# A change to a kernel

A Trainium2 kernel in raw Bass. Each change is traced through the code before it is run; then its result is given, and at the end why.

## The inputs

The reference program's inputs, by name, type and shape:

~~~text
L0_attn_hidden_states: float32 [1, 2048, 512]
L0_attn_w_in: float32 [1284, 512]
L0_attn_conv_w: float32 [768, 4]
L0_attn_conv_b: float32 [768]
L0_attn_A_log: float32 [4]
L0_attn_D: float32 [4]
L0_attn_dt_bias: float32 [4]
L0_attn_w_out: float32 [512, 512]
L0_attn_ln1_w: float32 [512]
L0_attn_ln2_w: float32 [512]
L0_attn_gate_w: float32 [1792, 512]
L0_attn_up_w: float32 [1792, 512]
L0_attn_down_w: float32 [512, 1792]
L0_ffn_qweight: int32 [512, 512]
L0_ffn_scales: float32 [512, 8]
L0_ffn_zeros: float32 [512, 8]
L0_ffn_lora_A: float32 [16, 512]
L0_ffn_lora_B: float32 [512, 16]
L0_ffn_bias: float32 [512]
~~~

## The kernel

This version passes the check below. Parts that the changes do not touch are left out, as marked.

~~~python
import itertools
from contextlib import ExitStack
import concourse.bass as bass
from concourse import mybir
ALU = mybir.AluOpType
ACT = mybir.ActivationFunctionType
F32 = mybir.dt.float32
F16 = mybir.dt.float16
BF16 = mybir.dt.bfloat16
I32 = mybir.dt.int32
AX_X = mybir.AxisListType.X
P = 128
EPS = 1e-5
ACT_SCALE = 2.0 ** 9
DOWN = ACT_SCALE ** -2
GATED_SCALE = 2.0 ** -48
W_TOP = 12
# ... lines 18 to 23 left out
def build(nc, x_in, w_in_t, conv_w, conv_b, a_log, d_skip, dt_bias, w_out_t, ln1_w, ln2_w,
          gate_t, up_t, down_t, q_t, scales_t, zeros_t, lora_a, lora_b_t, bias, out):
    T, DM = x_in.shape
    KB = DM // P
    NPROJ = w_in_t.shape[1]
    H = a_log.shape[1]
# ... lines 30 to 36 left out
    ST = 512
    NS = T // ST
    CH = ST // P
    NCH = T // P
    PAIR = 2 * P
    NP = INTER // PAIR
# ... lines 43 to 46 left out
    with ctx:
        def sb(name, shape, dt=F32):
            return ctx.enter_context(nc.sbuf_tensor(name, shape, dt))
        def sem(name):
# ... lines 51 to 57 stand in the diff
        h2 = sb("h2", [P, 2, KB, T], F16)
        h2T = [h2[:, p, :, :] for p in range(2)]
        n_row = (CB + ZB) * ST
        stage = sb("stage", [P, n_row])
        raw = sb("raw", [P, KB * NPROJ])
        raw_in = raw[:, :].rearrange("p (k n) -> p k n", k=KB)
        xbc, szs = ([t[:, b * ST:(b + n) * ST].rearrange("p (b t) -> p b t", b=n) for t in (stage, raw)]
# ... lines 65 to 71 stand in the diff
        nT = [n_T[:, 2 * s * KB * P:2 * (s + 1) * KB * P].rearrange("p (a k t) -> p a k t", a=2, k=KB) for s in range(2)]
        x_t = sb("x_t", [P, CH, DM])
        x_half = x_t[:, :, :].rearrange("p j n -> p (j n)").bitcast(F16)
# ... lines 75 to 78 left out
        n1 = sb("n1", [P, DM])
        n0_p, hn_p, h2n_p = (sb(name, [P, 2, DM], F16) for name in ("n0_p", "hn_p", "h2n_p"))
        x2 = sb("x2", [P, 2, DM])
        junk = sb("junk", [P, DM], BF16)
# ... lines 83 to 87 left out
        S = sb("S", [P, 2, H, P])
        ecs = sb("ecs", [P, 2, H, P])
        xds = sb("xds", [P, 2, H, P])
# ... lines 91 to 114 left out
        u3, c22, th_s = [[t[:, n, :, :].rearrange(flat4) for n in range(2)] for t in (S, ecs, xds)]
        p1s = h2n_p[:, :, :].rearrange("p a n -> p (a n)").bitcast(F32)
# ... lines 117 to 122 stand in the diff
        NPC = 3
# ... lines 124 to 159 left out
        d_ih = sb("d_ih", [P, 1])
        mx3 = sb("mx3", [P, 3])
        mxa3 = sb("mxa3", [P, 3])
        pw3 = sb("pw3", [P, 3])
# ... lines 164 to 170 left out
        d_tmp = sb("d_tmp", [P, 1])
        d_d = sb("d_d", [P, 3])
        st6 = sb("st6", [P, 2, 6])
        mv0, mvC = (sb(name, [P, NCH, 3]) for name in ("mv0", "mvC"))
        mv1 = sb("mv1", [P, NCH, 4])
        r0, rC = (sb(name, [P, NCH]) for name in ("r0", "rC"))
        b0, bC = (sb(name, [P, NCH]) for name in ("b0", "bC"))
        r1 = sb("r1", [P, NCH, 2])
        b1 = sb("b1", [P, NCH, 2])
        ssq = sb("ssq", [P, NCH])
        ms = sb("ms", [P, NCH])
        r2 = sb("r2", [P, NCH])
        NT = CH * H
        dt = sb("dt", [P, 2, NT])
        dA = sb("dA", [P, 3, 2 * NT])
        a_neg = sb("a_neg", [P, H])
        a_all = sb("a_all", [P, NT])
# ... lines 188 to 193 stand in the diff
        W_IN_PIECES = (slice(DI, DI + 2 * P), slice(DI + 2 * P, NPROJ), slice(0, DI))
        W_BANKS = ((4, 5), (6, 7))
        B_MAX = 6
        MAX_AT = (0, 2 * P)
# ... lines 198 to 203 stand in the diff
            return ORDERS[min(p, 1)]
# ... lines 205 to 208 left out
        def bank(b):
            return PS[:, b, :]
        def heads(b):
            return PS[:, b, :].rearrange("p (h q) -> p h q", h=H)
        def chunk_of(t, c):
            return t[:, bass.ds(c, 1), :].rearrange("p o n -> p (o n)")
# ... lines 215 to 218 left out
        s_win = [sem(f"s_win{k}") for k in range(KB)]; s_wout = sem("s_wout"); s_raw = sem("s_raw")
# ... lines 220 to 222 left out
        s_xb = [sem(f"s_xb{k}") for k in range(2)]
        s_cT = [sem(f"s_cT{k}") for k in range(NC)]
        e_const = sem("e_const"); e_parts = sem("e_parts")
# ... lines 226 to 235 stand in the diff
            sem(n) for n in "e_tapx e_taps e_tanh e_xbc e_tanh_z e_sz e_dt_mm e_spx e_dw e_cv".split())
        e_sp_neg, e_sp_exp, e_dA, e_cs_col, e_xB_tr, e_xB_T, e_cs, e_gap = (
            sem(n) for n in "e_sp_neg e_sp_exp e_dA e_cs_col e_xB_tr e_xB_T e_cs e_gap".split())
        e_Ld, e_wv, e_ecs, e_G, e_S, e_SD, e_cs_cut, e_cs_b = (
# ... lines 240 to 257 stand in the diff
        turn = itertools.cycle((B_P[2], B_P[0], B_P[1]))
        def put(key, done, b=None):
            b = next(turn) if b is None else b
            PLAN[key] = b, freed[b]
            freed[b] = done
        def put_proj(i, q):
            put(("proj", i, q), (e_conv, i * CB + q + 1) if q < CB else (e_sz, i * ZB + q - CB + 1))
# ... lines 265 to 269 left out
        for c in range(NCH):
            i, j = divmod(c, CH)
            if c + 2 * CH < NCH:
# ... lines 273 to 287 stand in the diff
        NU = (NP - 1) * 4
# ... lines 289 to 339 left out
        def _(sp_):
# ... lines 341 to 357 left out
            load_x(2, 2)
# ... lines 359 to 369 stand in the diff
                cols = bass.ds(p * PAIR, PAIR)
                if p > 1:
                    sp_.wait_ge(e_w_gu1d, p * 2 - 1)
# ... lines 373 to 387 left out
            def t2(c):
                sp_.wait_ge(e_h2_lo, c + 1)
                sp_.wait_ge(e_proj, (c // CH + 1) * NPL)
                across(tokens_of(h2, c), h2n_p[:, :, :], s_h2T)
# ... lines 392 to 410 left out
            for c in range(NCH):
# ... lines 412 to 414 left out
# ... lines 415 to 425 stand in the diff
            def c_t(c):
                sp_.wait_ge(e_cn_lo, c + 1)
# ... lines 428 to 440 left out
        def _(po):
            n_self = [0]
            def chain(ins):
                n_self[0] += 1
                ins.then_inc(e_pool, 1)
                po.wait_ge(e_pool, n_self[0])
            def rsqrt(dst, src):
                return po.tensor_tensor(dst, src, mhalf[:, 0:src.shape[-1]], ALU.pow)
            def shift(dst, r, mean):
# ... lines 450 to 457 stand in the diff
                if c >= 2:
                    po.wait_ge(*biased(c - 2))
# ... lines 460 to 467 stand in the diff
# ... lines 468 to 470 left out
                po.tensor_tensor(xbc[s][:, 2:CB, cols], xbc[s][:, 2:CB, cols], ecs[:, j % 2, :, :], ALU.mult).then_inc(e_Cdec, 1)
            def scan_d(c, j):
                po.wait_ge(e_S, c + 1)
# ... lines 474 to 483 stand in the diff
            rows = sel_rows[0:R_LORA, :].rearrange("p (k r) -> p k r", k=KB)
            po.memset(sel_rows[32:64, :], 0.0).then_inc(e_szero, 1)
            chain(po.memset(rows, float(RANK)))
            chain(po.affine_select(out=rows, in_=rows, compare_op=ALU.is_ge, fill=0.0,
                                   base=0, pattern=[[P, KB], [1, P]], channel_multiplier=-GROUP))
            chain(po.affine_select(out=rows, in_=rows, compare_op=ALU.is_ge, fill=0.0,
                                   base=GROUP - 1, pattern=[[-P, KB], [-1, P]], channel_multiplier=GROUP))
# ... lines 491 to 496 stand in the diff
            po.sem_inc(e_tab, 1)
# ... lines 498 to 539 left out
# ... lines 540 to 545 stand in the diff
# ... lines 546 to 551 left out
# ... lines 552 to 558 stand in the diff
                for n in T_EARLY.get(c, ()):
# ... lines 560 to 566 stand in the diff
            def t_op(q, n):
                t1, t3, t2_, t4 = (t_sum(q, r_) for r_ in range(4))
                def whole(dst, low, odd):
                    chain(po.tensor_tensor(dst, t_part(q, 0, low, odd), t_part(q, 1, low, odd), ALU.add))
                if n == 0:
                    po.wait_ge(s_h2T, T_SEEN[q] * 16)
                    if q == 0:
                        po.wait_ge(e_hn_lo, NCH)
                        po.wait_ge(s_n0T, (NCH - NF) * 16)
                        po.wait_ge(s_hT, (NCH - CH) * 16)
                    t_ready(q, T1)
                    whole(t1, 0, 0)
                elif n == 1:
                    t_ready(q, T3)
                    whole(t3, 0, 1)
                elif n == 2:
                    po.tensor_tensor(t1, t3, t1, ALU.subtract).then_inc(e_T, 1)
                elif n == 3:
                    t_ready(q, T2)
                    whole(t2_, 1, 1)
                elif n == 4:
                    po.wait_ge(e_T, 4 * q + 1)
                    po.tensor_tensor(t3, t2_, t3, ALU.subtract).then_inc(e_T, 1)
                elif n == 5:
                    po.wait_ge(e_T, 4 * q + 2)
                    po.tensor_tensor(t2_, t2_, t1, ALU.subtract).then_inc(e_T, 1)
                elif n == 6:
                    t_ready(q, T4)
                    whole(t4, 1, 0)
                else:
                    po.wait_ge(e_T, 4 * q + 3)
                    po.tensor_tensor(t4, t2_, t4, ALU.subtract).then_inc(e_T, 1)
# ... lines 599 to 611 left out
            def x_add(d):
# ... lines 613 to 620 left out
# ... lines 621 to 627 stand in the diff
                t_op(3, n)
            def unit(m):
# ... lines 630 to 633 left out
                if p + 1 < NP and n == 2:
# ... lines 635 to 642 stand in the diff
                po.tensor_tensor(chunk_of(xs, c), chunk_of(xs, c), hb[:, :], ALU.add).then_inc(e_c_bias, 1)
            for m in range(NU - 1):
# ... lines 645 to 659 left out
        def _(ac):
# ... lines 661 to 689 left out
            def hi2(c, j):
                ac.wait_ge(e_rms2, c + 1)
                if c > 0:
                    ac.wait_ge(s_h2T, c * 16)
                ac.activation(h2n_p[:, 0, :], x2[:, j % 2, :], ACT.Copy, scale=r2[:, c:c + 1]).then_inc(e_h2_hi, 1)
            def renorm(c):
                if c > 0:
                    ac.wait_ge(e_x2, c)
                ac.activation(n1[:, :], chunk_of(xs, c), ACT.Identity, scale=r1[:, c, 0:1], bias=b1[:, c, 0:1]).then_inc(e_n1, 1)
# ... lines 699 to 704 stand in the diff
# ... lines 705 to 805 left out
            def step(c):
# ... lines 807 to 813 left out
                if c > 0 and i_late < NS:
# ... lines 815 to 831 stand in the diff
                    hi1(a, a % CH)
                if c + 1 < NCH:
# ... lines 834 to 840 stand in the diff
                    if j != 2:
                        slot_a(i + 1, SLOTS[j][0])
# ... lines 843 to 845 left out
# ... lines 846 to 852 stand in the diff
# ... lines 853 to 855 left out
# ... lines 856 to 861 stand in the diff
                    ac.activation(w_ffn[0][:, k, :], wf[:, k, :], ACT.Copy, scale=sw[:, 0:1]).then_inc(e_fhi, 1)
# ... lines 863 to 871 left out
# ... lines 872 to 877 stand in the diff
# ... lines 878 to 995 left out
            def hi_s(m, ab):
                p, x, u = UNITS[m]
                i = 2 * u + ab
                ac.wait_ge(e_gated, 2 * NS + 2 * m + ab + 1)
                if p == 1 and x == 0:
                    ac.wait_ge(e_wo, NCH)
                elif x == 0:
                    ac.wait_ge(*tile_down(p - 2, i))
                else:
                    ac.wait_ge(*tile_down(p - 1, i))
                ac.activation(m_of(p, x)[:, 0, i, :], (c22 if ab else u3)[m % 2], ACT.Copy).then_inc(e_gated_hi, 1)
# ... lines 1007 to 1022 left out
            def gate_a(p, n):
                if n == 0:
                    ac.wait_ge(e_xbc, NS * CB)
                    ac.wait_ge(e_sz, NS * ZB)
                ac.wait_ge(e_gu, n + 1)
                ac.wait_ge(e_descale, 1)
                ac.activation(gt[:, n % 2, :], bank(gu_bank(p, n, 0)), ACT.Tanh, scale=dgh[:, 0:1]).then_inc(e_tanh_g, 1)
            def gate_b(p, n):
                k = order_of(p)[n]
                ac.wait_ge(e_gated, n + 1)
                ac.activation(m_of(p, k // NS)[:, 0, k % NS, :], gp[:, n % 2, :], ACT.Copy).then_inc(e_gated_hi, 1)
# ... lines 1034 to 1042 stand in the diff
            gate_b(0, EARLY_GU + 1)
# ... lines 1044 to 1096 left out
            def c_hi(c, k):
# ... lines 1098 to 1102 left out
                for dst in (c_n[k], c_np[k][:, 0, :]):
                    last = ac.activation(dst, chunk_of(xs, c), ACT.Identity, scale=rC[:, c:c + 1], bias=bC[:, c:c + 1])
# ... lines 1105 to 1112 stand in the diff
        @block.vector
        def _(ve):
            n_self = [0]
            def chain(ins):
                n_self[0] += 1
                ins.then_inc(e_dve, 1)
                ve.wait_ge(e_dve, n_self[0])
            def link(ins, s, count):
                ins.then_inc(s, 1)
                ve.wait_ge(s, count)
# ... lines 1123 to 1130 left out
            def power_of_two(pw_, sw_, top, link_):
                link_(ve.tensor_scalar(top, top, TINY, None, ALU.max))
# ... lines 1133 to 1141 stand in the diff
                else:
# ... lines 1143 to 1149 stand in the diff
                ve.scalar_tensor_tensor(w_rows[0:NG, :], zt[0:NG, :], -1.0, sc[0:NG, :], ALU.mult, ALU.mult).then_inc(e_zs, 1)
# ... lines 1151 to 1192 left out
            def w_in_lo(n):
                ve.wait_ge(e_whi, n + 1)
                piece = W_IN_PIECES[n]
                for k in range(KB):
                    last = ve.scalar_tensor_tensor(w_in[1][:, k, piece], raw_in[:, k, piece], lsw[:, k:k + 1], w_in[0][:, k, piece],
# ... lines 1198 to 1207 left out
            def lo2(c):
                ve.wait_ge(e_h2_hi, c + 1)
                ve.scalar_tensor_tensor(h2n_p[:, 1, :], x2[:, c % 2, :], r2[:, c:c + 1], h2n_p[:, 0, :],
                                        ALU.mult, ALU.subtract).then_inc(e_h2_lo, 1)
            def x1_stats(c, j, b):
                ve.wait_ge(e_ffn, c + 1)
# ... lines 1214 to 1220 stand in the diff
                if k == 0:
# ... lines 1222 to 1237 left out
            def scan1(c, j):
# ... lines 1239 to 1243 left out
                for h in range(H):
# ... lines 1245 to 1257 stand in the diff
                ve.wait_ge(e_ecs, c + 1)
                for h in range(H):
                    last = ve.scalar_tensor_tensor(state[:, h, :], state[:, h, :], ecs[:, s, h, P - 1:P], heads(B_SS)[:, h, :],
                                                   ALU.mult, ALU.add)
                last.then_inc(e_state, 1)
            def residual2(c, j):
                ve.wait_ge(e_n1, c + 1)
# ... lines 1265 to 1271 stand in the diff
                base = (i * CB + b - NPC) * 2
                for k in range(NTAP - 1):
                    if k > 0:
                        ve.wait_ge(e_tapx, base + k)
                    ins = ve.scalar_tensor_tensor(xbc[i % 2][:, b, :], pre[:, w, k:k + ST], cw[:, b, k:k + 1], xbc[i % 2][:, b, :],
# ... lines 1277 to 1417 left out
            def prologue():
# ... lines 1419 to 1424 left out
                lo0(6, 2)
# ... lines 1426 to 1431 stand in the diff
                for k in range(4):
                    cut_decay(0, k)
                taps(0, 3)
# ... lines 1435 to 1440 stand in the diff
# ... lines 1441 to 1446 left out
# ... lines 1447 to 1457 stand in the diff
                late = ()
                if c > 0:
                    i_late = (c - 1) // CH + 1
# ... lines 1461 to 1469 stand in the diff
# ... lines 1470 to 1476 left out
# ... lines 1477 to 1482 stand in the diff
                    lo0(a + 1, (a + 1) % CH)
                if a < NCH and not gate_mid:
# ... lines 1485 to 1498 stand in the diff
                    bound_g(1, 1)
# ... lines 1500 to 1514 left out
                if c == 2 * CH + 1:
# ... lines 1516 to 1523 stand in the diff
                        softplus(i + 1, 0)
                        softplus(i + 1, 1)
# ... lines 1526 to 1533 stand in the diff
                    slot_b(i + 1, SLOTS[j][0])
# ... lines 1535 to 1541 left out
                if c == 3 * CH + 2:
                    t_los(1, 0, 1, 2, 3)
                if c == 3 * CH + 3:
                    bound_row(1)
            prep0(0, 0)
            zero_rows()
# ... lines 1548 to 1574 left out
            x1_stats(5, 1, B_P[1])
            prep0(6, 2)
# ... lines 1577 to 1583 stand in the diff
# ... lines 1584 to 1589 left out
            def gate_lo(p, n):
# ... lines 1591 to 1593 left out
                ve.tensor_tensor(lo_, gp[:, n % 2, :], hi, ALU.subtract).then_inc(e_gated_lo, 1)
# ... lines 1595 to 1601 stand in the diff
                    ve.wait_ge(e_down, c + 1)
                    ve.scalar_tensor_tensor(xs[:, c, :], bank(4 + t), d_d[:, 0:1], xs[:, c, :], ALU.mult, ALU.add).then_inc(e_acc, 1)
# ... lines 1604 to 1682 left out
            def tail(t):
                ve.wait_ge(e_down, 2 * CH + t + 1)
                ve.wait_ge(*added(DOWNS.index((NP - 2, t))))
                link(ve.scalar_tensor_tensor(chunk_of(xs, t), bank(tail_bank(t)), d_d[:, (NP - 1) % 3:(NP - 1) % 3 + 1], chunk_of(xs, t), ALU.mult, ALU.add),
# ... lines 1687 to 1693 stand in the diff
            def c_out(c, k):
                ve.wait_ge(e_cffn, c + 1)
                ve.wait_ge(e_c_bias, c + 1)
# ... lines 1697 to 1707 stand in the diff
# ... lines 1708 to 1735 left out
        def _(pe):
            def product(out_, lhs, rhs, n_k, first=True, last=True):
                todo = [(k, a, b) for k in range(n_k) for a, b in PARTS]
                for n, (k, a, b) in enumerate(todo):
                    ins = pe.matmul(out_, lhs(a, b, k), rhs(a, b, k), start=first and n == 0, stop=last and n == len(todo) - 1)
                return ins
# ... lines 1742 to 1836 left out
            def s2_inner(c, j):
                s = j % 2
                pe.wait_ge(e_xds, c + 1)
                if c > 0:
                    pe.wait_ge(e_state, c)
# ... lines 1842 to 1855 stand in the diff
# ... lines 1856 to 1879 left out
            def bound_turn(p):
                pe.wait_ge(e_max, 2 + p + 1)
                if p < 2:
                    pe.wait_ge(*PLAN["mx", p][1])
                elif p == 2:
                    pe.wait_ge(e_acc, 2 * CH)
                else:
                    pe.wait_ge(e_wscale, p)
                b = PLAN["mx", p][0] if p < 2 else B_MX
                pe.transpose(PS[0:3, b, 0:P], mx3[:, :], ident[:, :]).then_inc(e_maxT, 1)
            def bound_spread(p):
                b = PLAN["mx", p][0] if p < 2 else B_MX
                pe.wait_ge(e_max1, 2 + p + 1)
                pe.matmul(PS[:, b, P:P + 3], ones3[:, :], mdg[:, :], start=True, stop=True).then_inc(e_all, 1)
            def step(c):
# ... lines 1895 to 1904 left out
# ... lines 1905 to 1910 stand in the diff
# ... lines 1911 to 1913 left out
                else:
# ... lines 1915 to 1928 stand in the diff
            def first_t0(c):
                pe.wait_ge(e_n0_hi, c + 1)
# ... lines 1931 to 1979 left out
            def gate_up(p, n):
# ... lines 1981 to 1991 left out
                elif n == EARLY_GU:
                    pe.wait_ge(e_gated, EARLY_GU)
# ... lines 1994 to 2001 stand in the diff
# ... lines 2002 to 2009 left out
            def down(i):
                for t in range(CH):
                    n = i * CH + t
                    if n - (CH - 1) > 0:
                        pe.wait_ge(e_acc, n - (CH - 1))
                    if n == CH - 1:
# ... lines 2016 to 2021 stand in the diff
# ... lines 2022 to 2154 left out
~~~

## The check

Each version is built for the chip and then run in the instruction-level simulator with its race detector on. The run must end, and the outputs must be finite and agree with the reference within bounds. A version can fail by a data race, a semaphore race, a deadlock, NaN or inf, wrong values, a read of memory that it has not written, or a refusal by the build. The simulator fills memory that was never written with NaN and refuses most reads of bytes that still belong to an earlier tile.

## Change 1, to the kernel above

~~~diff
--- before.py
+++ after.py
@@ -51,7 +51,7 @@
             return ctx.enter_context(nc.semaphore(name))
         w_ffn = [sb(f"w_ffn{p}", [P, KB, DM], F16) for p in range(2)]
         w_in = [sb(f"w_in{p}", [P, KB, NPROJ], F16) for p in range(2)]
-        w_out = sb("w_out", [P, H, DM])
+        w_out = sb("w_out", [P, 2, H, DM], F16)
         raw_gu = sb("raw_gu", [P, 2, KB, PAIR])
         raw_d = sb("raw_d", [P, 2, DM])
         xs = sb("xs", [P, NCH, DM])
@@ -65,7 +65,7 @@
                     for b, n in ((0, CB), (CB, ZB)))
         def gated_home(t):
             return t.bitcast(F16).rearrange("p (a i t) -> p a i t", a=2, i=NS)
-        homes = [gated_home(t) for t in (stage[:, 0:2048], stage[:, 2048:4096], w_out[:, :, :].rearrange("p h n -> p (h n)"))]
+        homes = [gated_home(t) for t in (stage[:, 0:2048], stage[:, 2048:4096], w_out[:, :, :, :].rearrange("p a h n -> p (a h n)").bitcast(F32))]
         def m_of(p, x):
             return homes[(2 * p + x) % 3]
         n_T = sb("n_T", [P, 2 * 2 * KB * P], F16)
@@ -117,6 +117,7 @@
         d_tmps = [x2[:, 0, :], x2[:, 1, :], n0[:, :]]
         early = h2[:, :, :, :].rearrange("p a k t -> p (a k) t").bitcast(F32)
         q_raw = early.bitcast(I32)[:, 0:KB, DM:2 * DM]
+        wo_raw = early[:, 0:H, DM:2 * DM]
         wf = early[:, KB:2 * KB, DM:2 * DM]
         NG = zeros_t.shape[0]
         NF = CH + 2
@@ -188,6 +189,13 @@
         ncs = sb("ncs", [P, 2, NT])
         sp = sb("sp", [P, 6, NT])
         wv = sb("wv", [P, 2, H])
+        y_hl = sb("y_hl", [P, 2, H, P], F16)
+        over = sb("over", [P, 1])
+        halves = sb("halves", [P, 2])
+        ssy = sb("ssy", [P, NCH])
+        y_m = sb("y_m", [P, NCH, 2])
+        y_s = sb("y_s", [P, NCH, 2])
+        wo_s = sb("wo_s", [P, 4])
         PS = ctx.enter_context(nc.psum_tensor("PS", [P, 8, 512], F32))
         B_P = (0, 1, 2)
         B_TA, B_TB, B_G, B_CS, B_YT, B_SS = range(2, 8)
@@ -198,6 +206,8 @@
         SLOTS = ((0, 1, 2), (3, 4), (5, 6, 7), (8, 9))
         NPL = CB + ZB
         DT_AT, COL_AT, ROW_AT = 2 * P, 2 * P + 32, 3 * P
+        SUM_AT = COL_AT + CH * H
+        Y_TOP, Y_TINY = 14, 2.0 ** -100
         ORDERS = ((0, 1, 2, 4, 5, 6, 3, 7), tuple(range(2 * NS)))
         EARLY_GU = 4
         def order_of(p):
@@ -226,10 +236,10 @@
         e_max = sem("e_max"); e_maxT = sem("e_maxT"); e_max1 = sem("e_max1"); e_all = sem("e_all"); e_wsum = sem("e_wsum"); e_scale = sem("e_scale"); e_whi = sem("e_whi"); e_wlo = sem("e_wlo"); e_small = sem("e_small"); e_fhi = sem("e_fhi"); e_flo = sem("e_flo")
         e_tab = sem("e_tab"); e_zero = sem("e_zero"); e_wzero = sem("e_wzero"); e_szero = sem("e_szero"); e_zs = sem("e_zs")
         e_aexp = sem("e_aexp"); e_wf = sem("e_wf"); e_dve = sem("e_dve"); e_pool = sem("e_pool")
-        e_x_bn, e_x_var, e_x_rstd, e_x_scale, e_n0_hi, e_n0_lo, e_n0_tr = (
-            sem(n) for n in "e_x_bn e_x_var e_x_rstd e_x_scale e_n0_hi e_n0_lo e_n0_tr".split())
-        e_n0T, e_ffn, e_x1, e_x1_bn, e_x1_var, e_rms1, e_hn_scale = (
-            sem(n) for n in "e_n0T e_ffn e_x1 e_x1_bn e_x1_var e_rms1 e_hn_scale".split())
+        e_x_var, e_x_scale, e_n0_hi, e_n0_lo, e_n0_tr = (
+            sem(n) for n in "e_x_var e_x_scale e_n0_hi e_n0_lo e_n0_tr".split())
+        e_n0T, e_ffn, e_x1, e_x1_var, e_hn_scale = (
+            sem(n) for n in "e_n0T e_ffn e_x1 e_x1_var e_hn_scale".split())
         e_hn_hi, e_hn_lo, e_proj, e_conv, e_hist = (
             sem(n) for n in "e_hn_hi e_hn_lo e_proj e_conv e_hist".split())
         e_tapx, e_taps, e_tanh, e_xbc, e_tanh_z, e_sz, e_dt_mm, e_spx, e_dw, e_cv = (
@@ -240,18 +250,20 @@
             sem(n) for n in "e_Ld e_wv e_ecs e_G e_S e_SD e_cs_cut e_cs_b".split())
         e_Cdec, e_xds, e_Y, e_y, e_dstate, e_state, e_n1, e_wo = (
             sem(n) for n in "e_Cdec e_xds e_Y e_y e_dstate e_state e_n1 e_wo".split())
-        e_x2, e_ssq, e_ms, e_rms2, e_h2_hi, e_h2_lo = (
-            sem(n) for n in "e_x2 e_ssq e_ms e_rms2 e_h2_hi e_h2_lo".split())
+        e_ysum, e_yall, e_ym, e_yscale, e_yhi, e_ylo = (
+            sem(n) for n in "e_ysum e_yall e_ym e_yscale e_yhi e_ylo".split())
+        e_x2, e_ssq, e_rms2, e_h2_hi, e_h2_lo = (
+            sem(n) for n in "e_x2 e_ssq e_rms2 e_h2_hi e_h2_lo".split())
         e_h2T, e_ncs, e_gu, e_tanh_g, e_silu_g, e_gated, e_gated_hi = (
             sem(n) for n in "e_h2T e_ncs e_gu e_tanh_g e_silu_g e_gated e_gated_hi".split())
         e_T, e_thi, e_tlo, e_norm, e_sadd, e_add, e_dn, e_ev, e_p1, = (
             sem(n) for n in "e_T e_thi e_tlo e_norm e_sadd e_add e_dn e_ev e_p1 ".split())
         e_gated_lo, e_down, e_acc, e_w_gu0, e_w_gu1d, e_w_hi, e_fold, e_mk = (
             sem(n) for n in "e_gated_lo e_down e_acc e_w_gu0 e_w_gu1d e_w_hi e_fold e_mk".split())
-        e_scx, e_wscale, e_dsx, e_descale, e_c_var, e_c_rstd, e_c_scale = (
-            sem(n) for n in "e_scx e_wscale e_dsx e_descale e_c_var e_c_rstd e_c_scale".split())
-        e_cn_hi, e_cn_lo, e_cffn, e_c_bias, e_out, e_c_bn = (
-            sem(n) for n in "e_cn_hi e_cn_lo e_cffn e_c_bias e_out e_c_bn".split())
+        e_scx, e_wscale, e_descale, e_c_var, e_c_scale = (
+            sem(n) for n in "e_scx e_wscale e_descale e_c_var e_c_scale".split())
+        e_cn_hi, e_cn_lo, e_cffn, e_c_bias, e_out, = (
+            sem(n) for n in "e_cn_hi e_cn_lo e_cffn e_c_bias e_out".split())
         W_HI_G = [4 * p - 1 for p in range(NP)]
         PLAN = {}
         freed = {B_P[0]: (e_x1, NF - 1), B_P[1]: (e_x1, NF), B_P[2]: (e_n0T, NF)}
@@ -273,15 +285,15 @@
                 put(("f", c + 2 * CH), (e_x1, c + 2 * CH + 1))
             if c == 2 * CH + 2:
                 put(("mx", 0), (e_scx, 1))
+            if c > 0:
+                put(("w", c - 1), (e_x2, c), None if i + 1 < NS else B_P[2])
             if i + 1 < NS:
-                put_proj(i + 1, SLOTS[j][0])
+                for q in SLOTS[j]:
+                    put_proj(i + 1, q)
             else:
                 put(("gu", j, 0), (e_gated, j + 1), B_P[0])
                 put(("gu", j, 1), (e_gated, j + 1), B_P[1])
-            put(("w", c), (e_x2, c + 1), None if i + 1 < NS else B_P[2])
-            if i + 1 < NS:
-                for q in SLOTS[j][1:]:
-                    put_proj(i + 1, q)
+        PLAN["w", NCH - 1] = B_CS, (e_gap, NCH)
         PLAN["mx", 1] = B_SS, (e_state, NCH)
         def gu_bank(p, n, g):
             return PLAN["gu", n, g][0] if p == 0 and n < EARLY_GU else 2 * (n % 2) + g
@@ -359,11 +371,12 @@
             load_x(3, 3)
             for k in range(KB):
                 sp_.dma_start(raw_in[:, k, :], w_in_v[:, k, :]).then_inc(s_win[k], 16)
-            sp_.dma_start(w_out[:, :, :], w_out_t.rearrange("(h p) n -> p h n", p=P)).then_inc(s_wout, 16)
             sp_.dma_start(cb[:, :], conv_b).then_inc(s_small, 16)
             sp_.dma_start(dsk[:, :], d_skip.broadcast_to([P, H])).then_inc(s_small, 16)
             sp_.dma_start(dtb[:, :], dt_bias.broadcast_to([P, H])).then_inc(s_small, 16)
             sp_.dma_start(ln2[:, :], ln2_w).then_inc(s_small, 16)
+            sp_.wait_ge(e_wf, KB)
+            sp_.dma_start(wo_raw, w_out_t.rearrange("(h p) n -> p h n", p=P)).then_inc(s_wout, 16)
             gate_v = gate_t.rearrange("(k p) f -> p k f", p=P)
             up_v = up_t.rearrange("(k p) f -> p k f", p=P)
             def load_pair(p):
@@ -415,11 +428,12 @@
                 if c == 3 * CH + 1:
                     sp_.wait_ge(e_w_gu1d, 2)
                     load_pair(1)
-                if c > 0:
-                    t2(c - 1)
+                if c > 1:
+                    t2(c - 2)
                 if a < NCH:
                     t1(a)
                     next_x(a)
+            t2(NCH - 2)
             t2(NCH - 1)
             for p in range(2, NP):
                 load_pair(p)
@@ -450,8 +464,7 @@
                 return po.tensor_scalar(dst, r, mean, -1.0, ALU.mult, ALU.mult)
             def ln0(c, j):
                 po.wait_ge(e_x_var, c + 1)
-                rsqrt(r0[:, c:c + 1], mv0[:, c, 2:3]).then_inc(e_x_rstd, 1)
-                po.wait_ge(e_x_rstd, c + 1)
+                chain(rsqrt(r0[:, c:c + 1], mv0[:, c, 2:3]))
                 shift(b0[:, c:c + 1], r0[:, c:c + 1], mv0[:, c, 0:1]).then_inc(e_x_scale, 1)
             def xb(c, j):
                 po.wait_ge(e_n0_hi, c + 1)
@@ -460,8 +473,7 @@
                 po.dma_start(x_t[:, j, :], hb[:, :], accum_op=ALU.add).then_inc(s_xb[c % 2], 16)
             def ln1_chain(c, j):
                 po.wait_ge(e_x1_var, c + 1)
-                rsqrt(r1[:, c, :], mv1[:, c, 2:4]).then_inc(e_rms1, 1)
-                po.wait_ge(e_rms1, c + 1)
+                chain(rsqrt(r1[:, c, :], mv1[:, c, 2:4]))
                 shift(b1[:, c, :], r1[:, c, :], mv1[:, c, 0:1]).then_inc(e_hn_scale, 1)
             def scan_c(c, j):
                 cols = slice(j * P, (j + 1) * P)
@@ -474,10 +486,12 @@
                 chain(po.affine_select(out=S[:, j % 2, :, :], in_=S[:, j % 2, :, :], compare_op=ALU.is_ge, fill=0.0,
                                        base=0, pattern=[[0, H], [1, P]], channel_multiplier=-1))
                 po.tensor_tensor(S[:, j % 2, :, :], S[:, j % 2, :, :], d_diag[:, :, :], ALU.add).then_inc(e_SD, 1)
+            def y_scale(c):
+                po.wait_ge(e_ym, c + 2)
+                po.tensor_tensor(y_s[:, c, :], y_m[:, c, :], halves[:, :], ALU.pow).then_inc(e_yscale, 1)
             def rms2(c, j):
                 po.wait_ge(e_ssq, c + 1)
-                po.tensor_scalar(ms[:, c:c + 1], ssq[:, c:c + 1], DOWN / DM, EPS * DOWN, ALU.mult, ALU.add).then_inc(e_ms, 1)
-                po.wait_ge(e_ms, c + 1)
+                chain(po.tensor_scalar(ms[:, c:c + 1], ssq[:, c:c + 1], DOWN / DM, EPS * DOWN, ALU.mult, ALU.add))
                 rsqrt(r2[:, c:c + 1], ms[:, c:c + 1]).then_inc(e_rms2, 1)
                 po.wait_ge(e_x2, c + 1)
                 po.dma_start(chunk_of(xs, c), x2[:, j % 2, :], accum_op=ALU.add).then_inc(s_acc[c % 2], 16)
@@ -491,6 +505,9 @@
             po.sem_inc(e_tab, 1)
             chain(po.memset(mhalf[:, :], -0.5))
             chain(po.memset(ones3[:, :], 1.0))
+            chain(po.memset(over[:, :], 2.0 ** (-2 * Y_TOP)))
+            chain(po.memset(halves[:, 0:1], -0.5))
+            chain(po.memset(halves[:, 1:2], 0.5))
             chain(po.memset(ident[:, :], 0.0))
             chain(po.affine_select(out=ident[:, :], in_=ident[:, :], compare_op=ALU.not_equal, fill=1.0,
                                    base=0, pattern=[[-1, P]], channel_multiplier=1))
@@ -540,6 +557,8 @@
             scan_d(0, 0)
             def step(c):
                 a = c + 2 * CH
+                if c > 0:
+                    y_scale(c - 1)
                 if a < NCH:
                     ln1_chain(a, a % CH)
                 if c + 1 < NCH:
@@ -552,7 +571,8 @@
                 early_sums = c in (3 * CH, 3 * CH + 1)
                 if early_sums:
                     sums(c)
-                rms2(c, c % CH)
+                if c > 0:
+                    rms2(c - 1, (c - 1) % CH)
                 if not early_sums:
                     sums(c)
             def sums(c):
@@ -560,7 +580,7 @@
                     t_op(n // N_TOP, n % N_TOP)
             N_TOP = 8
             T_EARLY = {2 * CH + 2: range(0, 4), 2 * CH + 3: range(4, 8), 3 * CH: range(8, 12),
-                       3 * CH + 1: range(12, 16), 3 * CH + 2: range(16, 20)}
+                       3 * CH + 1: range(12, 16)}
             def t_ready(q, r_):
                 if q > 0:
                     po.wait_ge(e_tlo, 4 * (q - 1) + r_ + 1)
@@ -621,7 +641,11 @@
                 po.dma_start(chunk_of(xs, c), d_tmps[d % 3], accum_op=ALU.add).then_inc(s_acc[d % 3], 16)
             for c in range(NCH):
                 step(c)
-            for n in range(4, N_TOP):
+            y_scale(NCH - 1)
+            for n in range(2):
+                t_op(2, n)
+            rms2(NCH - 1, CH - 1)
+            for n in range(2, N_TOP):
                 t_op(2, n)
             s_adds(1)
             for n in range(N_TOP):
@@ -635,8 +659,7 @@
                     s_adds(p + 1)
             def c_norm(c, k):
                 po.wait_ge(e_c_var, c + 1)
-                rsqrt(rC[:, c:c + 1], mvC[:, c, 2:3]).then_inc(e_c_rstd, 1)
-                po.wait_ge(e_c_rstd, c + 1)
+                chain(rsqrt(rC[:, c:c + 1], mvC[:, c, 2:3]))
                 shift(bC[:, c:c + 1], rC[:, c:c + 1], mvC[:, c, 0:1]).then_inc(e_c_scale, 1)
             def c_bias(c):
                 po.wait_ge(e_cn_hi, c + 1)
@@ -699,6 +722,23 @@
             def square(c, j):
                 ac.wait_ge(e_x2, c + 1)
                 ac.activation(junk[:, :], x2[:, j % 2, :], ACT.Square, accum_out=ssq[:, c:c + 1]).then_inc(e_ssq, 1)
+            def y_of(c):
+                return szs[(c // CH) % 2][:, :, (c % CH) * P:(c % CH + 1) * P]
+            def y_sum(c):
+                ac.wait_ge(e_y, c + 1)
+                ac.activation(junk[:, :].rearrange("p (h t) -> p h t", h=H), y_of(c), ACT.Square, accum_out=ssy[:, c:c + 1]).then_inc(e_ysum, 1)
+            def y_hi(c):
+                ac.wait_ge(e_yscale, c + 1)
+                if c > 0:
+                    ac.wait_ge(e_wo, c)
+                ac.activation(y_hl[:, 0, :, :], y_of(c), ACT.Copy, scale=y_s[:, c, 0:1]).then_inc(e_yhi, 1)
+            def wo_sum():
+                ac.wait_ge(s_wout, 16)
+                ac.activation(xds[:, :, :, :].rearrange("p s h t -> p (s h t)").bitcast(BF16).rearrange("p (h n) -> p h n", h=H), wo_raw,
+                              ACT.Abs, accum_out=wo_s[:, 0:1]).then_inc(e_ysum, 1)
+            def wo_hi():
+                ac.wait_ge(e_ym, 1)
+                ac.activation(w_out[:, 0, :, :], wo_raw, ACT.Copy, scale=wo_s[:, 2:3]).then_inc(e_yhi, 1)
             def scan1(c, j):
                 s = j % 2
                 ac.wait_ge(e_xB_tr, c + 1)
@@ -815,17 +855,19 @@
                     for q in late[1:]:
                         slot_a(i_late, q)
                     slot_b(i_late, late[0])
+                if c > 0:
+                    y_hi(c - 1)
                 if a + 1 < NCH:
                     hi0(a + 1, (a + 1) % CH)
                 if c > 0 and i_late < NS:
                     for q in late[1:]:
                         slot_b(i_late, q)
-                if 0 < c <= 3 * CH:
-                    hi2(c - 1, (c - 1) % CH)
+                if 1 < c <= 3 * CH:
+                    hi2(c - 2, c % CH)
                 if c + 1 < NCH:
                     scan_decay(c + 1, (c + 1) % CH)
                 if c > 3 * CH:
-                    hi2(c - 1, (c - 1) % CH)
+                    hi2(c - 2, c % CH)
                 if j == 2 and i + 1 < NS:
                     slot_a(i + 1, SLOTS[j][0])
                 if a < NCH:
@@ -834,7 +876,9 @@
                     scan2(c + 1, (c + 1) % CH)
                 if c == 3 * CH:
                     t_his(0, 0, 1, 2, 3)
-                renorm(c)
+                if c > 0:
+                    renorm(c - 1)
+                y_sum(c)
                 if c == 3 * CH + 2:
                     t_his(1, 0, 1, 2, 3)
                 if i + 1 < NS:
@@ -846,7 +890,8 @@
                 else:
                     gate_a(0, j)
                     gate_b(0, j)
-                square(c, j)
+                if c > 0:
+                    square(c - 1, (c - 1) % CH)
                 if i + 1 < NS:
                     slot_a(i + 1, SLOTS[j][1])
                 if c in (2 * CH - 2, 2 * CH - 1):
@@ -856,6 +901,7 @@
                 if c == 2 * CH + 3:
                     cut_b()
             def prologue():
+                wo_sum()
                 conv_pre(0)
                 hi1(4, 0)
                 for k in range(KB):
@@ -872,6 +918,7 @@
                 hi0(7, 3)
                 conv(0, 3)
                 conv_post(2)
+                wo_hi()
                 conv(0, 4)
                 tanh(0, 3)
                 hi1(6, 2)
@@ -1034,9 +1081,13 @@
             prologue()
             for c in range(NCH):
                 step(c)
+            y_hi(NCH - 1)
+            hi2(NCH - 2, CH - 2)
+            gate_a(0, EARLY_GU)
+            renorm(NCH - 1)
+            gate_b(0, EARLY_GU)
+            square(NCH - 1, CH - 1)
             hi2(NCH - 1, CH - 1)
-            gate_a(0, EARLY_GU)
-            gate_b(0, EARLY_GU)
             for part in range(3):
                 norm(1, part)
             gate_a(0, EARLY_GU + 1)
@@ -1105,8 +1156,8 @@
                 last.then_inc(e_cn_hi, 1)
             for m in range(NU):
                 unit(m)
+            hi_s(NU - 1, 0)
             c_hi(NC - 1, NC - 1)
-            hi_s(NU - 1, 0)
             hi_s(NU - 1, 1)
             for c in range(NC, NCH):
                 c_hi(c, c % NC)
@@ -1133,9 +1184,9 @@
                 link_(ve.tensor_scalar(pw_.bitcast(I32), top.bitcast(I32), 0x7F800000, None, ALU.bitwise_and))
                 link_(ve.tensor_scalar(sw_.bitcast(I32), pw_.bitcast(I32), 0x7F800000, None, ALU.bitwise_xor))
                 link_(ve.tensor_scalar(sw_, sw_, 2.0 ** (W_TOP - 1), None, ALU.mult))
-            def stats(src, mv, stat, e_link, base, e_ve):
-                link(ve.bn_stats(stat, src), e_link, base + 1)
-                link(ve.bn_aggr(mv[:, 0:2], stat), e_link, base + 2)
+            def stats(src, mv, stat, e_ve):
+                chain(ve.bn_stats(stat, src))
+                chain(ve.bn_aggr(mv[:, 0:2], stat))
                 if mv.shape[-1] > 3:
                     ve.tensor_scalar(mv[:, 2:3], mv[:, 1:2], EPS, None, ALU.add)
                     ve.tensor_scalar(mv[:, 3:4], mv[:, 1:2], (1.0 + EPS) * DOWN, EPS * EPS * DOWN, ALU.mult, ALU.add).then_inc(e_ve, 1)
@@ -1143,7 +1194,7 @@
                     ve.tensor_scalar(mv[:, 2:3], mv[:, 1:2], EPS, DOWN, ALU.add, ALU.mult).then_inc(e_ve, 1)
             def prep0(c, j):
                 ve.wait_ge(s_x[j], (c * 1 + (CH - j)) * (16 // CH))
-                stats(x_t[:, j, :], mv0[:, c, :], st6[:, 0, :], e_x_bn, c * 2, e_x_var)
+                stats(x_t[:, j, :], mv0[:, c, :], st6[:, 0, :], e_x_var)
             def zero_rows():
                 ve.wait_ge(s_la, 64)
                 ve.wait_ge(e_wzero, 2)
@@ -1214,7 +1265,7 @@
                 ve.wait_ge(*biased(c))
                 link(ve.scalar_tensor_tensor(chunk_of(xs, c), bank(b), 0.5 / ACT_SCALE if c < NF else d_f[:, :], x_t[:, j, :], ALU.mult, ALU.add),
                      e_x1, c + 1)
-                stats(chunk_of(xs, c), mv1[:, c, :], st6[:, 1, :], e_x1_bn, c * 2, e_x1_var)
+                stats(chunk_of(xs, c), mv1[:, c, :], st6[:, 1, :], e_x1_var)
             def cut_decay(i, k):
                 base = i * 3
                 rows = PS[:, B_TB, ROW_AT:ROW_AT + P]
@@ -1245,13 +1296,31 @@
                     last = ve.scalar_tensor_tensor(S[:, s, h, :], heads(B_G)[:, h, :], dt[:, (c // CH) % 2, j * H + h:j * H + h + 1], Ld[:, h, :],
                                                    ALU.mult, ALU.mult)
                 last.then_inc(e_S, 1)
+            def y_max(c):
+                ve.wait_ge(e_yall, c + 1)
+                ve.tensor_scalar(y_m[:, c, :], PS[:, B_TB, SUM_AT:SUM_AT + 1].broadcast_to([P, 2]), Y_TINY, None, ALU.max).then_inc(e_ym, 1)
+            def y_lo(c):
+                cols = slice((c % CH) * P, (c % CH + 1) * P)
+                ve.wait_ge(e_yhi, c + 2)
+                ve.scalar_tensor_tensor(y_hl[:, 1, :, :], szs[(c // CH) % 2][:, :, cols], y_s[:, c, 0:1], y_hl[:, 0, :, :],
+                                        ALU.mult, ALU.subtract).then_inc(e_ylo, 1)
+            def wo_scale():
+                top, pw_, sw_, back = (wo_s[:, n:n + 1] for n in range(4))
+                ve.wait_ge(e_ysum, 1)
+                power_of_two(pw_, sw_, top, chain)
+                chain(ve.tensor_scalar(back, pw_, d_ih[:, :], 2.0 ** -W_TOP, ALU.mult, ALU.mult))
+                ve.sem_inc(e_ym, 1)
+            def wo_lo(h):
+                ve.wait_ge(e_yhi, 1)
+                ve.scalar_tensor_tensor(w_out[:, 1, h, :], wo_raw[:, h, :], wo_s[:, 2:3], w_out[:, 0, h, :],
+                                        ALU.mult, ALU.subtract).then_inc(e_ylo, 1)
             def gate_y(c, j):
                 cols = slice(j * P, (j + 1) * P)
                 ve.wait_ge(e_Y, c + 1)
                 if j == 0:
                     ve.wait_ge(e_sz, (c // CH + 1) * ZB)
                 y = szs[(c // CH) % 2][:, :, cols]
-                ve.scalar_tensor_tensor(y, heads(B_YT), d_ih[:, :], y, ALU.mult, ALU.mult).then_inc(e_y, 1)
+                ve.scalar_tensor_tensor(y, heads(B_YT), wo_s[:, 3:4], y, ALU.mult, ALU.mult).then_inc(e_y, 1)
             def advance(c, j):
                 s = j % 2
                 ve.wait_ge(e_dstate, c + 1)
@@ -1265,7 +1334,7 @@
                 ve.wait_ge(e_wo, c + 1)
                 if c - 1 > 0:
                     ve.wait_ge(*x2_added(c - 2))
-                ve.tensor_tensor(x2[:, j % 2, :], n1[:, :], bank(PLAN["w", c][0]), ALU.add).then_inc(e_x2, 1)
+                ve.scalar_tensor_tensor(x2[:, j % 2, :], bank(PLAN["w", c][0]), y_s[:, c, 1:2], n1[:, :], ALU.mult, ALU.add).then_inc(e_x2, 1)
             def taps(i, b, beside=None):
                 w = b % 2
                 ve.wait_ge(e_conv, i * CB + (b + 1))
@@ -1426,6 +1495,7 @@
                 for k in range(3, 18):
                     softplus(0, k)
                 silu(0, 0)
+                wo_scale()
                 w_in_lo(2)
                 lo1(5, 1)
                 silu(0, 1)
@@ -1435,6 +1505,7 @@
                 x1_stats(6, 2, PLAN["f", 6][0])
                 lo0(7, 3)
                 silu(0, 2)
+                wo_lo(0)
                 taps(0, 4)
                 silu(0, 3)
                 lo1(6, 2)
@@ -1447,11 +1518,14 @@
                 silu(0, 5)
                 silu_z(0, 1)
                 prep0(9, 1)
+                wo_lo(1)
                 weights(0, 0)
                 silu_z(0, 2)
                 scan1(0, 0)
                 lo1(7, 3)
+                wo_lo(2)
                 silu_z(0, 3)
+                wo_lo(3)
             def step(c):
                 i, j = divmod(c, CH)
                 a = c + 2 * CH
@@ -1461,9 +1535,14 @@
                     if i_late < NS:
                         late = SLOTS[(c - 1) % CH][1:]
                 gate_mid = (j == 2 and a < NCH) or (2 * CH - 1 <= c <= 3 * CH and j != 2)
+                if c > 0:
+                    y_max(c - 1)
                 if c == 2 * CH + 2:
                     bound_row(0)
-                if c == 2 * CH + 2 or c >= 3 * CH + 1:
+                if c == 2 * CH + 2:
+                    gate_y(c, j)
+                if c >= 3 * CH + 1:
+                    y_lo(c - 1)
                     gate_y(c, j)
                 if late:
                     slot_a(i_late, late[0], {1: 3, 2: 12}.get(j))
@@ -1477,6 +1556,8 @@
                     slot_b(i_late, late[0])
                 if a < NCH:
                     x1_stats(a, a % CH, PLAN["f", a][0])
+                if 0 < c < 3 * CH + 1:
+                    y_lo(c - 1)
                 for q in late[1:]:
                     slot_b(i_late, q)
                 if a + 1 < NCH:
@@ -1485,14 +1566,14 @@
                     gate_y(c, j)
                 if c == 2 * CH + 2:
                     scale_read(0)
-                if 0 < c <= 3 * CH:
-                    lo2(c - 1)
+                if 1 < c <= 3 * CH:
+                    lo2(c - 2)
                 advance(c, j)
                 if c + 1 < NCH:
                     weights(c + 1, (c + 1) % CH)
                     scan1(c + 1, (c + 1) % CH)
                 if c > 3 * CH:
-                    lo2(c - 1)
+                    lo2(c - 2)
                 if c == 3 * CH:
                     t_los(0, 0, 1, 2, 3)
                 if c == 3 * CH + 2:
@@ -1516,8 +1597,8 @@
                     maximum_gu(1).then_inc(e_max, 1)
                 if c == 2 * CH + 3:
                     cut_a()
-                if j == 2 and i + 1 < NS:
-                    residual2(c, j)
+                if c > 0:
+                    residual2(c - 1, (c - 1) % CH)
                 if i + 1 < NS:
                     slot_a(i + 1, SLOTS[j][0], {1: 9}.get(j))
                     if j == 0:
@@ -1526,8 +1607,6 @@
                         softplus(i + 1, 2)
                 else:
                     gate_up(0, j)
-                if j != 2 or i + 1 == NS:
-                    residual2(c, j)
                 if c == 3 * CH:
                     cut_b()
                 if i + 1 < NS:
@@ -1577,7 +1656,7 @@
             def descale(p):
                 back = 2.0 ** -W_TOP / ACT_SCALE
                 ve.tensor_scalar(dgh[:, p % 2:p % 2 + 1], pw3[:, 0:1], 0.5 * back, None, ALU.mult)
-                link(ve.tensor_scalar(d_tmp[:, :], pw3[:, 0:1], pw3[:, 1:2], pw3[:, 2:3], ALU.mult, ALU.mult), e_dsx, p + 1)
+                chain(ve.tensor_scalar(d_tmp[:, :], pw3[:, 0:1], pw3[:, 1:2], pw3[:, 2:3], ALU.mult, ALU.mult))
                 ve.tensor_scalar(d_d[:, p % 3:p % 3 + 1], d_tmp[:, :], 0.5 * back * back / GATED_SCALE * 2.0 ** -W_TOP, None, ALU.mult).then_inc(e_descale, 1)
             def gate_up(p, n):
                 s = n
@@ -1595,7 +1674,6 @@
             prologue()
             for c in range(NCH):
                 step(c)
-            lo2(NCH - 1)
             def down(i):
                 for t in range(CH):
                     c = i * CH + t
@@ -1687,7 +1765,7 @@
                      e_acc, 2 * CH + t + 1)
                 c_stats(t, t)
             def c_stats(c, k):
-                stats(chunk_of(xs, c), mvC[:, c, :], st6[:, k % 2, :], e_c_bn, c * 2, e_c_var)
+                stats(chunk_of(xs, c), mvC[:, c, :], st6[:, k % 2, :], e_c_var)
             def c_lo(c, k):
                 ve.wait_ge(e_cn_hi, c + 1)
                 lo(c_np[k], c_n[k]).then_inc(e_cn_lo, 1)
@@ -1697,11 +1775,16 @@
                 if c >= NC:
                     ve.wait_ge(s_o[k], (c // NC) * 16)
                 ve.scalar_tensor_tensor(o_t[k], bank(k), d_f[:, :], chunk_of(xs, c), ALU.mult, ALU.add).then_inc(e_out, 1)
+            y_max(NCH - 1)
+            y_lo(NCH - 1)
+            lo2(NCH - 2)
             gate_up(0, EARLY_GU)
+            residual2(NCH - 1, CH - 1)
             scale_read(1)
             scales(1)
             descale(1)
             gate_lo(0, EARLY_GU)
+            lo2(NCH - 1)
             gate_up(0, EARLY_GU + 1)
             gate_lo(0, EARLY_GU + 1)
             down(0)
@@ -1842,14 +1925,14 @@
                 pe.matmul(heads(B_SS), tm[:, s, 1, :], xds[:, s, :, :], start=True, stop=True).then_inc(e_dstate, 1)
             def w(c):
                 b, freed = PLAN["w", c]
-                y = szs[(c // CH) % 2]
-                if c == 0:
-                    pe.wait_ge(s_wout, 16)
-                pe.wait_ge(e_y, c + 1)
+                pe.wait_ge(e_ylo, H + c + 1)
                 pe.wait_ge(*freed)
-                for h in range(H):
-                    last = pe.matmul(bank(b), y[:, h, (c % CH) * P:(c % CH + 1) * P], w_out[:, h, :], start=h == 0, stop=h == H - 1)
-                last.then_inc(e_wo, 1)
+                product(bank(b), lambda a, b, h: y_hl[:, a, h, :], lambda a, b, h: w_out[:, b, h, :], H).then_inc(e_wo, 1)
+            def y_over(c):
+                pe.wait_ge(e_ysum, c + 2)
+                if c > 0:
+                    pe.wait_ge(e_ym, c + 1)
+                pe.matmul(PS[:, B_TB, SUM_AT:SUM_AT + 1], ssy[:, c:c + 1].broadcast_to([P, P]), over[:, :], start=True, stop=True).then_inc(e_yall, 1)
             def conv_taps(b):
                 if b == 0:
                     pe.wait_ge(e_dw, NPC)
@@ -1905,6 +1988,8 @@
                 s2_inner(c, j)
                 if c + 1 < NCH:
                     s1_bc(c + 1)
+                if c > 0:
+                    w(c - 1)
                 if i + 1 < NS:
                     proj(i + 1, SLOTS[j][0])
                     if j == 0:
@@ -1915,14 +2000,15 @@
                     gate_up(0, j)
                 if c == 2 * CH + 2:
                     bound_spread(0)
-                w(c)
                 if c == 2 * CH + 2:
                     csm(i + 1)
                 if c == NCH - 1:
                     bound_turn(1)
                 if i + 1 < NS:
-                    for q in SLOTS[j][1:]:
+                    for n, q in enumerate(SLOTS[j][1:]):
                         proj(i + 1, q)
+                        if n == 0:
+                            y_over(c)
             def keep_warm(n):
                 for _ in range(n):
                     pe.matmul(bank(B_SS), junk[:, 0:P], junk[:, :], start=True, stop=True)
@@ -1994,8 +2080,10 @@
                 else:
                     pe.wait_ge(e_gated, n - 1)
                 if n == EARLY_GU + 1:
-                    pe.wait_ge(e_x2, NCH)
+                    pe.wait_ge(e_x2, NCH - 1)
                 for g in range(2):
+                    if n < EARLY_GU and g == 1:
+                        y_over(NCH - CH + n)
                     last = product(bank(gu_bank(p, n, g)), lambda a, b, kb: w_gu[b][:, g, kb, x * P:(x + 1) * P],
                                    lambda a, b, kb: h2T[a][:, kb, i * ST:(i + 1) * ST], KB)
                 last.then_inc(e_gu, 1)
@@ -2016,6 +2104,7 @@
                         pe.wait_ge(e_wscale, 2)
                     gated_product(4 + t, 0, n).then_inc(e_down, 1)
             gate_up(0, EARLY_GU)
+            w(NCH - 1)
             bound_spread(1)
             gate_up(0, EARLY_GU + 1)
             pe.wait_ge(e_state, NCH)
~~~

### Trace

1. Diff in order.
- `w_out` becomes `[P, 2, H, DM]` F16, and `homes[2]` is rebuilt over it. `wo_raw` is a new view over `h2`.
- New tiles are `y_hl, over, halves, ssy, y_m, y_s, wo_s`, with the new PSUM column `SUM_AT` in bank `B_TB`.
- Several link semaphores are dropped. `e_ysum, e_yall, e_ym, e_yscale, e_yhi, e_ylo` are new.
- `PLAN`: `w(c-1)` is placed before the projections of step c, and `w(15)` gets `B_CS`.
- SP: the `w_out` load goes to `wo_raw` after `e_wf`, and `t2` lags by one more chunk.
- Pool: `y_scale` is new, `rms2` lags by one, `T_EARLY` is shorter, and links become `chain`.
- ACT: `y_sum, y_hi, wo_sum, wo_hi` are new, `hi2`/`renorm`/`square` lag by one, and the tail order changes.
- DVE: `y_max, y_lo, wo_scale, wo_lo` are new, and `residual2` and `lo2` lag by one.
- PE: `w` is a split product, `y_over` is new, `w(c-1)` runs in step c, and the `e_x2` wait at n=5 becomes `NCH - 1`.

2. Shapes. `heads` splits 512 columns into H blocks of 128, so H=4, and DM=512 fits one bank. The step constants reach 3*CH+3, so NCH=16 and T=2048. Old `w_out` was 4*512*4 = 8192 bytes; the new one is 2*4*512*2 = 8192. `homes[2]` is 2048 fp32 in both. New tiles add about 2 KiB (`y_hl`) plus small columns. The total cannot be formed from the printed lines, and growth is small.

3. `wo_raw = early[:, 0:H, DM:2*DM]` covers the same bytes as `q_raw`, tokens 1024 to 2047 of the first half of `h2`. Does the DMA overwrite live `q_raw`? SP waits `e_wf >= KB` first, the count that marks the conversion into `wf`; the incrementing lines are left out. `wf` uses rows 4 to 7 and is disjoint. The first `t2` that lands there is chunk 8, behind `e_h2_lo >= 9`. DVE issues that after `wo_lo(3)`, the last reader. Closed at that end for `t2`.

4. `wo_sum` writes `xds` as bf16: 1024 fp32 = 2048 bf16 = 4*512, a fit. `e_ysum` reaches 1, then `wo_scale` runs on DVE. Its steps are all `chain`ed before `ve.sem_inc(e_ym, 1)`, so the bare increment follows completed work. `wo_hi` waits `e_ym >= 1`, and `wo_lo` waits `e_yhi >= 1`. `gate_y` reads `wo_s[:, 3:4]`, written by a chained instruction. Column 2 is `sw_` and column 3 is `back`, as the unpacking says.

5. Counts. `e_ysum`: 1 from `wo_sum`, c+2 after `y_sum(c)`; `y_over(c)` waits c+2. `e_yall`: c+1. `e_ym`: 1 from `wo_scale`, c+2 after `y_max(c)`; `y_scale(c)` waits c+2. `e_yhi`: 1, then c+2; `y_lo(c)` waits c+2. `e_ylo`: four `wo_lo` plus c+1; `w(c)` waits H+c+1. At c=0, 7 and 15 the values 5, 12 and 20 match. Each semaphore has one incrementing engine in program order, apart from none shared.

6. Reuse. `y_hi(c)` overwrites `y_hl[0]` after `e_wo >= c`, that is after `w(c-1)`. `y_lo(c)` follows `y_hi(c)`, so half 1 is free as well. `y_over(c)` overwrites the sum column after `e_ym >= c+1`, when `y_max(c-1)` has read it. `renorm(c)` waits `e_x2 >= c`. In the steps `junk` is written only by ACT here.

7. Columns of bank 3: `COL_AT` is 288, plus 16 gives `SUM_AT` 304, below `ROW_AT` 384. `y_over` is a complete one-matmul group. Its `start` clears bits of the whole bank, per the Trainium skill's PSUM page, which hurts only an open accumulation there; none is printed. That page also warns of collisions by bank and quadrant whatever the columns. The transposes and their waits in `B_TB` are in left-out lines, so overlap of `y_max(c)` with PE writes in step c+1 stays unproved either way.

8. Values. Sum of squares times 2^-28 spread over all partitions is clamped to 2^-100. Pow -0.5 gives the down-scale and pow +0.5 its inverse, used in `residual2` as `y_s[:, c, 1:2]`. |y|·s ≤ 2^14, within fp16. The `w_out` scale is undone in `gate_y` by `back = pw * d_ih * 2^-12`, before the sum, so the inverse is consistent. `PARTS` chooses the hi/lo products as elsewhere.

9. Deadlock trial, step c=5. PE: `s2_inner(5)`, `s1_bc(6)`, `w(4)`. `w(4)` needs `y_lo(4)`, which needs `y_hi(4)`, `y_scale(4)`, `y_max(4)` and `y_over(4)`. That last was issued in PE step 4 and needs `y_sum(4)` and `gate_y(4)`. No term lies behind `w(4)`. PE projections then may need `e_x2 >= 5`: `residual2(4)` stands before DVE's `slot_a(i+1, ...)`, and `renorm(4)` stands before `y_sum(5)`. `y_over(5)` needs `y_sum(5)`, whose `gate_y(5)` waits for `e_Y`, raised by `s2_state(5)`. For c=12 to 15, `gate_up(0, j)` issues `y_over(12+j)` before its second product. ACT `y_sum` stands before `gate_a(0, j)`. No cycle. `PLAN` puts `w(c-1)` before all slots, matching PE order.

10. Does `gate_up` on PE issue `y_over` again for p>0, since the condition lacks p? `gate_a` waits `e_gu >= n+1` with no p term, and units count `e_gated` from 2*NS, so this routine serves p=0 only.

11. Pool sums. `T_EARLY` covers 0 to 15; the tail runs `t_op(2, 0..1)`, `rms2(15)`, `t_op(2, 2..7)`: each once. `rms2` now lags, so `s_h2T` at step 10 can reach at most 10 and at step 12 at most 11 before Pool moves on. `T_SEEN` is left out; a value above these would deadlock. Not shown.

12. `x2` slots. `residual2(15)` writes slot 1, last holding chunk 13. `lo2(13)` is in DVE step 15, after `e_h2_hi` 14, and `x2_added(13)` is waited. `lo2(14)` precedes it and reads slot 0. Fine.

13. Tail banks. `w(15)` writes bank 5, freed by `e_gap` 16. `gate_up(0, 5)` uses banks 2 and 3. Bank 2 held `w(14)`, released by `e_x2 >= 15`. Bank 3 was read by `y_max(15)`, which precedes `y_lo(15)`, on which `w(15)` waited. Then `down(0)` writes banks 4+t. Is t=1, bank 5, behind `residual2(15)`? `e_x2 >= 16` is no longer waited at n=5. `e_wscale >= 2`, issued by DVE after `residual2(15)`, is waited only at n=3. `e_max1` and `e_state` come earlier. What remains is in `gated_product` and the lines after `e_state`, both left out. This is an open suspicion, not a shown fault.

14. Last units. ACT now does `hi_s(NU-1, 0)` before `c_hi`; it depends on `e_gated` and `tile_down` of earlier work, and nothing printed makes those wait on that `c_hi`. `st6` links by `chain` keep the same waits.

15. Weighing. The counts, reuse waits, scales and the per-step order close. The riskiest new access is `w(15)` in bank 5 before `down(0)`, with `y_max` in bank 3 next. For the main new path, `pe.wait_ge(e_ylo, H + c + 1)` closes the operands of `w`. No certain fault follows from printed lines, so the forecast is a pass, with a race as the leading alternative.

Verdict before the run: it passes the check (chance of passing: 64 in 100).

### Result

The version failed with a data race.

~~~text
PsumBankConflict: PSUM bank conflict (core 0): DVE READ(PS) and the earlier PE WRITE(PS) both use PSUM bank 3, partitions 0-31, and nothing orders them: the earlier instruction is PE instruction #382 and engine DVE is only synchronized with PE instructions through #369.
Prior Instruction I-6294 :  PE Matmult wait:S[e_ysum]>=2 out=[dt.float32@PS_set+1840:[[4096, 128], [1, 1]]] in=[dt.float32@over_set:[[1, 128], [1, 1]], dt.float32@ssy_set:[[16, 128], [0, 128]]] start_tensor_calc=True stop_tensor_calc=True tile_size=(128, 128) tile_position=(0, 0)  update:S[e_yall]++1
Current Instruction I-3670 : DVE TensorScalarPtr wait:S[e_dt_mm]>=2 out=[dt.float32@sp_set:[[96, 128], [1, 16]]] in=[dt.float32@PS_set+1792:[[4096, 128], [1, 16]], dt.float32@d_i_set:[[1, 128], [1, 1]], dt.float32@dtb_set:[[4, 128], [0, 4], [1, 4]]] op0=AluOpType.mult reverse0=False op1=AluOpType.add reverse1=False apply_transpose=False is_tensor_scalar_addr=False is_scalar_tensor_tensor=True is_tensor_tensor_scan=False negate_second_output=False  update:S[e_spx]++1
~~~

## Trying a fix

The prior PE write at `PS_set+1840` is `y_over(0)`: 3*512 + `SUM_AT` 304, after `e_ysum` 2. The current DVE read at 1792 is 3*512 + `DT_AT` 256, most likely `softplus(1, 0)`. It waits only for `e_dt_mm`; PE #382 comes after #369, the last PE instruction DVE knows. `y_over` waits for `y_sum` and the previous `y_max`, neither of which follows this read. Different columns of one bank still conflict, so the fault is placing the sum in `B_TB`. In `B_YT`, `y_sum(c)` already follows the `gate_y(c)` read; PE must only wait for `y_max(c)` before the next step. That wait also covers step c's DVE reads of bank 3. Likewise `residual2(15)` reads bank 5 before `down(0)` rewrites it; `e_x2 >= NCH` restores that order.

~~~diff
--- before.py
+++ after.py
@@ -1299,5 +1299,5 @@
             def y_max(c):
                 ve.wait_ge(e_yall, c + 1)
-                ve.tensor_scalar(y_m[:, c, :], PS[:, B_TB, SUM_AT:SUM_AT + 1].broadcast_to([P, 2]), Y_TINY, None, ALU.max).then_inc(e_ym, 1)
+                ve.tensor_scalar(y_m[:, c, :], PS[:, B_YT, SUM_AT:SUM_AT + 1].broadcast_to([P, 2]), Y_TINY, None, ALU.max).then_inc(e_ym, 1)
             def y_lo(c):
                 cols = slice((c % CH) * P, (c % CH + 1) * P)
@@ -1933,5 +1933,5 @@
                 if c > 0:
                     pe.wait_ge(e_ym, c + 1)
-                pe.matmul(PS[:, B_TB, SUM_AT:SUM_AT + 1], ssy[:, c:c + 1].broadcast_to([P, P]), over[:, :], start=True, stop=True).then_inc(e_yall, 1)
+                pe.matmul(PS[:, B_YT, SUM_AT:SUM_AT + 1], ssy[:, c:c + 1].broadcast_to([P, P]), over[:, :], start=True, stop=True).then_inc(e_yall, 1)
             def conv_taps(b):
                 if b == 0:
@@ -2010,4 +2010,5 @@
                         if n == 0:
                             y_over(c)
+                pe.wait_ge(e_ym, c + 2)
             def keep_warm(n):
                 for _ in range(n):
@@ -2108,4 +2109,5 @@
             bound_spread(1)
             gate_up(0, EARLY_GU + 1)
+            pe.wait_ge(e_x2, NCH)
             pe.wait_ge(e_state, NCH)
             for n in range(NS + 2, 2 * NS):
~~~

`gate_y(c)`, `y_sum(c)`, `y_over(c)`, `y_max(c)` and the next `s2_diag` become one chain on bank 6; `e_ym` is c+2 after `y_max(c)`. `y_max(c)` opens the next DVE step and needs only work PE has issued by then. Both new waits therefore look free of cycles, and no space is added. Remaining risks are a left-out use of bank 6, a DVE step that needs later PE work, and faults the first message hid. Chance of passing: 66 in 100.

The patched version failed with a data race.

~~~text
RaceCondition: Single-core race (core 0)
WRITE(junk) without proper synchronization with prior op WRITE(junk) which is Activation instruction #204, but this WRITE is only synchronized with Activation instructions through #203.
Prior Instruction I-1660 : ACT Activation wait:S[e_y]>=3 out=[dt.bfloat16@junk_set:[[512, 128], [1, 512]], dt.float32@ssy_set+2:[[16, 128], [1, 1]]] in=[dt.float32@stage_set+3328:[[5120, 128], [512, 4], [1, 128]], 0, 1, 0] func=ActivationFunctionType.Square  update:S[e_ysum]++1
Current Instruction I-1665 : ACT Activation wait:S[e_x2]>=2 out=[dt.bfloat16@junk_set:[[512, 128], [1, 512]], dt.float32@ssq_set+1:[[16, 128], [1, 1]]] in=[dt.float32@x2_set+512:[[1024, 128], [1, 512]], 0, 1, 0] func=ActivationFunctionType.Square  update:S[e_ssq]++1
~~~

### A second try, on top of the first

The bank conflict of the first try no longer shows; a fault that it hid now does. The prior write is `y_sum(2)`: `e_y` 3, `ssy_set+2`, Activation instruction #204, which raises `e_ysum` to 4. The current write is `square(1)`: `e_x2` 2, `ssq_set+1`. Both fill `junk`. The change added `y_sum(c)` to each ACT step ahead of `square(c - 1)`, and `residual2(c - 1)`, which supplies `e_x2`, does not depend on `y_sum(c)`; here only #203 is covered. So `square(c)` must wait for `y_sum(c + 1)`, at count c+3, capped at NCH+1 because the last `y_sum` ends there. The opposite order already closes: `hi2(c - 2)` stands before `y_sum(c)` and follows `square(c - 2)` through `e_ssq` and `e_rms2`.

~~~diff
--- before.py
+++ after.py
@@ -722,4 +722,5 @@
             def square(c, j):
                 ac.wait_ge(e_x2, c + 1)
+                ac.wait_ge(e_ysum, min(c + 3, NCH + 1))
                 ac.activation(junk[:, :], x2[:, j % 2, :], ACT.Square, accum_out=ssq[:, c:c + 1]).then_inc(e_ssq, 1)
             def y_of(c):
~~~

For `square(1)` the count is 4, exactly what `y_sum(2)` raises; for `square(14)` and `square(15)` it is 17, reached by `y_sum(15)`. Each awaited instruction stands earlier in ACT's own order, so no cycle arises and no tile grows. The run got only as far as the third chunk, so later steps, the Pool sums against `T_SEEN` and the tail's banks remain untested and could still show a fault. Chance of passing: 66 in 100.

The patched version passed the check.

The run confirms that the patched version, which was not run on a chip, meets neither race. The patch removes the bank conflict and orders the two writes of `junk`, but it adds more order than needed: the wait at each step's end holds PE until DVE opens the next one, while bank 6 needs it only before `s2_diag`. For `junk` the wait is shown only to quiet the check: its one printed reader is `keep_warm`, and no printed line uses what that computes. That `B_YT` has no other user while the steps run, and that `down(0)` lacked an order, rested on left-out lines. The added `e_x2` wait was not tested alone.

## Why change 1 failed

The first rule is in the message and in the Trainium skill's PSUM page: accesses are guarded by bank and quadrant, and disjoint columns do not help. That page measured a TensorE write against a VectorE read as error 1004 and found that colliding readers mostly get wrong data, so a run on the chip would be at fault whenever the two overlap. Before the change there was no `y_over` for this read to meet; after it, the read waits on `e_dt_mm`, and the message shows DVE ordered only through PE #369.

The second rule: in this check, the order of two instructions on one engine other than TensorE does not order their writes to the same bytes. A wait or an explicit drain has to show that the first one has completed. Before the change, `hi2(c - 1)` stood between `square(c - 1)` and `square(c)` and, through `e_rms2` and `e_ssq`, gave that wait. `y_sum` put a write of `junk` between them that nothing in `square` waited for.

The trace in hindsight. Step 7 went wrong. It checked columns, quoted the bank rule, then asked only about `y_max(c)` against PE writes and the transposes of `B_TB`. The new writer `y_over` against the old DVE readers of the bank was never tried, though `DT_AT, COL_AT, ROW_AT` lie in the bank that `SUM_AT` extends and `cut_decay` reads `PS[:, B_TB, ROW_AT:ROW_AT + P]` on DVE.

Step 6 also went wrong. It passed over `junk` with the remark that only ACT writes it here. Two ACT writes still need a wait between them, and the second run failed on exactly that pair. Step 15 then said that the reuse waits close, which was false for bank 3 and for `junk`, named only `y_max` as the risk in bank 3, and forecast a pass.

Step 13's suspicion was reasonable, though the waits in `gated_product` and the lines after the wait on `e_state` are not printed and may already give the order. `w(15)` sits in bank 5, `down(0)` at t=1 writes bank 5, and the changed wait reaches only `NCH - 1`. The patched version adds `pe.wait_ge(e_x2, NCH)` ahead of `down(0)`, so it does not depend on those waits. Whether the failing version would have hit it was not shown by any run.

To carry over. When a change puts a small PSUM result in spare columns of a bank already in use, pair the new writer with every other engine's access to that bank and quadrant, and find a wait for each pair in both directions. Do the same for a scratch tile that gains a second writer, even when both writers run on one engine.
